# A change to a kernel

A Trainium2 kernel in raw Bass. Each change is traced through the code before it is run; then its result is given, and at the end why.

## The kernel

This version passes the check below. Parts that the changes do not touch are left out, as marked.

~~~python
from contextlib import ExitStack
import concourse.bass as bass
from concourse import mybir
ALU = mybir.AluOpType
ACT = mybir.ActivationFunctionType
AX = mybir.AxisListType
F32 = mybir.dt.float32
F16 = mybir.dt.float16
U32 = mybir.dt.uint32
P = 128
HEADS = 16
DH = 64
EPS = 1e-5
OPERAND_BITS = 10
FOLD_BITS = -13
XN_BITS = 8
PROB_BITS = 14
WF_BITS = 13
def flamingo_layer(nc, x, ctx_in, g_xattn, g_ffn, wq, wk, wv, wo, bo, ffn_w, ffn_b, logits, u, out):
    B, SQ, D = x.shape
    _, J, CD = ctx_in.shape
    ID = HEADS * DH
    HJ = HEADS * J
    NOPS = ffn_w.shape[0]
    KT = D // P
    CT = CD // P
    HP = ID // P
    BJ = B * J
    NQ = SQ // P
    NC = -(-HJ // P)
    BODY = (NC - 1) * P
    TAIL = HJ - BODY
    TH = TAIL // 2
    LOW = NC * P
    KEYS = 2 * NC * P
    assert TAIL % 2 == 0 and TAIL + TH <= P
    HB = 512 // J
    BANKS = [(h, min(h + HB, HEADS)) for h in range(0, HEADS, HB)]
    NT = B * NQ
    FIRST = 6
    LOOPS = (NT - 3 - FIRST) // B
    assert B == 4 and D == 512 and len(BANKS) == 3
    with ExitStack() as stack:
        def sb(name, shape, dt=F32):
            return stack.enter_context(nc.sbuf_tensor(name, shape, dt))
        def sem(name):
            return stack.enter_context(nc.semaphore(name))
        A_WORDS = KT * B * HJ
        VW_WORDS = KT * B * KEYS // 2
        SLOT_WORDS = B * KEYS // 2
# ... lines 51 to 57 stand in the diff
        vw = vw_arena[:, :].bitcast(F16).rearrange("p (t b c n) -> p t b c n", t=KT, b=B, n=P)
        ident = sb("ident", [P, P])
        cst = sb("cst", [P, 64])
        stats = sb("stats", [P, 64])
        pick = sb("pick", [1, 80])
        pick_idx = sb("pick_idx", [1, 8], U32)
        class Carve:
            def __init__(self, base):
                self.base, self.at = base, 0
            def take(self, words):
                self.at += words
                return self.base[:, self.at - words:self.at]
        slots_at = A_WORDS - (KT - 1) * SLOT_WORDS
        slots = big[:, slots_at:A_WORDS + SLOT_WORDS].bitcast(F16).rearrange("p (t b n) -> p t b n", t=KT, b=B)
        assert HP * D <= slots_at
        wo_split = big[:, 0:HP * D].bitcast(F16).rearrange("p (s h n) -> p s h n", s=2, h=HP)
        c = Carve(big[:, slots_at:A_WORDS])
        vT = c.take(HP * BJ).rearrange("p (h n) -> p h n", h=HP)
        ctx_raw = c.take(B * CD)[0:J, :].rearrange("p (b n) -> p b n", b=B)
        wv_raw = c.take(CT * ID).rearrange("p (k n) -> p k n", k=CT)
        wk_raw = c.take(CT * ID).rearrange("p (k n) -> p k n", k=CT)
# ... lines 79 to 93 stand in the diff
        c = Carve(arena)
        xin = c.take(2 * D).rearrange("p (r n) -> p r n", r=2)
        xn = c.take(D)
        xs = c.take(D).bitcast(F16).rearrange("p (s n) -> p s n", s=2)
        xT = c.take(D).bitcast(F16).rearrange("p (s k n) -> p s k n", s=2, k=KT)
        wf_raw = arena[:, c.at:c.at + KT * D].rearrange("p (k n) -> p k n", k=KT)
        x2n = c.take(D)
        x2s = c.take(D).bitcast(F16).rearrange("p (s n) -> p s n", s=2)
        x2T = c.take(D).bitcast(F16).rearrange("p (s k n) -> p s k n", s=2, k=KT)
        outb = c.take(2 * D).rearrange("p (r n) -> p r n", r=2)
        assert c.at <= SLOT_WORDS and 3 * D + 2 * D >= KT * D
        c.at = SLOT_WORDS
        res = c.take(4 * D).rearrange("p (r n) -> p r n", r=4)
        probs = c.take(HJ)
        ps = c.take(KEYS // 2).bitcast(F16)
        pT = c.take(KEYS // 2).bitcast(F16).rearrange("p (c n) -> p c n", n=P)
# ... lines 110 to 116 stand in the diff
        neg_half = cst[:, 40:41]
# ... lines 118 to 123 stand in the diff
        o_ps, f_ps = banks[:, 3, :], banks[:, 4, :]
        ctx_loaded, wq_loaded, wk_loaded = sem("ctx_loaded"), sem("wq_loaded"), sem("wk_loaded")
        wv_loaded = [sem(f"wv_loaded{n}") for n in range(2)]
        wo_loaded, wf_loaded, small_loaded, gates_loaded, bias_loaded = sem("wo_loaded"), sem("wf_loaded"), sem("small_loaded"), sem("gates_loaded"), sem("bias_loaded")
        ident_zero, ident_ready, diag_zeroed, pads_set = sem("ident_zero"), sem("ident_ready"), sem("diag_zeroed"), sem("pads_set")
        ctxT_done, ctxT_copied = sem("ctxT_done"), sem("ctxT_copied")
        k_done, k_copied, v_done, v_copied = sem("k_done"), sem("k_copied"), sem("v_done"), sem("v_copied")
        amax_ready, amax_shared, pow2_ready, scale_ready = sem("amax_ready"), sem("amax_shared"), sem("pow2_ready"), sem("scale_ready")
# ... lines 132 to 140 stand in the diff
        consts_set = sem("consts_set")
        x_loaded = [sem(f"x_loaded{r}") for r in range(2)]
        turn_due = sem("turn_due")
        out_stored = [sem(f"out_stored{r}") for r in range(2)]
        x_stats, x_var, ve1_ready, x_rstd, xn_ready, res_ready = (
            sem("x_stats"), sem("x_var"), sem("ve1_ready"), sem("x_rstd"), sem("xn_ready"), sem("res_ready"))
        x_hi, x_lo, xT_turned = sem("x_hi"), sem("x_lo"), sem("xT_turned")
        s_done, mx_ready, shifted, exp_done = sem("s_done"), sem("mx_ready"), sem("shifted"), sem("exp_done")
# ... lines 149 to 153 left out
        x2_hi, x2_lo, x2T_turned, f_done, out_ready = (
            sem("x2_hi"), sem("x2_lo"), sem("x2T_turned"), sem("f_done"), sem("out_ready"))
        block = stack.enter_context(nc.Block())
        def tile(q, b, lag):
            return q + (b + lag) // B, (b + lag) % B
        def valid(q):
            return not isinstance(q, int) or 0 <= q < NQ
        def nth(q, b, per=1):
            return q * (B * per) + b * per
# ... lines 163 to 169 stand in the diff
            with eng.Fori(FIRST // B, FIRST // B + LOOPS) as q:
                for n in range(B):
# ... lines 172 to 191 stand in the diff
            sp.dma_start(pick[0:1, 0:NOPS], logits.rearrange("(a n) -> a n", a=1)).then_inc(small_loaded, 16)
            sp.dma_start(pick[0:1, 8:8 + NOPS], u.rearrange("(a n) -> a n", a=1)).then_inc(small_loaded, 16)
            for n in range(2):
                cols = slice(n * ID // 2, (n + 1) * ID // 2)
                sp.dma_start(wv_raw[:, :, cols], wv.rearrange("(k p) n -> p k n", p=P)[:, :, cols]).then_inc(wv_loaded[n], 16)
            sp.dma_start(wq_raw, wq.rearrange("(k p) n -> p k n", p=P)).then_inc(wq_loaded, 16)
            sp.dma_start(wo_raw, wo.rearrange("(h p) n -> p h n", p=P)).then_inc(wo_loaded, 16)
            sp.dma_start(wk_raw, wk.rearrange("(k p) n -> p k n", p=P)).then_inc(wk_loaded, 16)
# ... lines 200 to 227 stand in the diff
                q3, b3 = tile(q, b, -3)
                ql, bl = tile(q, b, 3)
                if valid(q3):
                    sp.wait_ge(out_ready, nth(q3, b3) + 1)
                    sp.dma_start(out[b3, bass.ds(q3 * P, P), :], outb[:, b3 % 2, :]).then_inc(out_stored[b3 % 2], 16)
                if valid(q2):
                    if positive(q2, b2, 1):
                        due(f_done, nth(q2, b2))
                    due(x2_lo, nth(q2, b2) + 1)
# ... lines 237 to 250 stand in the diff
                    else:
                        sp.wait_ge(pad_zeroed, 1)
                    due(p_tail, nth(q, b) + 1)
                    due(p_lo, nth(q, b) + 1)
                    sp.dma_start_transpose(pT, ps).then_inc(pT_turned, 16)
            steps(sp, step)
            for r in range(2):
                sp.wait_ge(out_stored[r], 16 * (NT // 2))
        @block.gpsimd
        def _(pool):
# ... lines 261 to 264 left out
            pool.dma_start(gate_in[:, 0:1], g_xattn.rearrange("(a n) -> a n", a=1).to_broadcast([P, 1])).then_inc(gates_loaded, 16)
            pool.dma_start(gate_in[:, 1:2], g_ffn.rearrange("(a n) -> a n", a=1).to_broadcast([P, 1])).then_inc(gates_loaded, 16)
            nc.gpsimd.memset(neg_half, -0.5).then_inc(consts_set, 1)
# ... lines 268 to 304 stand in the diff
                q1, b1 = tile(q, b, 1)
                q2, b2 = tile(q, b, -2)
                if valid(q2):
                    pool.wait_ge(x2_var, nth(q2, b2) + 1)
                    nc.gpsimd.tensor_tensor(ve2, mv2[:, 1:2], eps, ALU.add).then_inc(ve2_ready, 1)
# ... lines 310 to 327 stand in the diff
            steps(pool, step, fill)
        @block.scalar
        def _(act):
            def context():
                for b in range(B):
                    act.wait_ge(ctxT_done, b + 1)
                    nc.scalar.copy(ctxT[:, :, b * J:(b + 1) * J],
                                   banks[:, b, 0:CT * J].rearrange("p (k n) -> p k n", k=CT)).then_inc(ctxT_copied, 1)
# ... lines 336 to 340 left out
            nc.scalar.activation(pick[0:1, 33:34], pick[0:1, 32:33], ACT.Ln).then_inc(pick_step, 1)
            nc.scalar.activation(pick[0:1, 40:48], pick[0:1, 8:16], ACT.Ln).then_inc(pick_step, 1)
            act.wait_ge(pick_step, 5)
# ... lines 344 to 401 stand in the diff
                act.wait_ge(wf_loaded, 16)
                nc.scalar.activation(wf_split[:, 0, :, :], wf_raw, ACT.Copy, scale=scl[:, WF:WF + 1]).then_inc(wf_hi, 1)
            def step(q, b):
                q1, b1 = tile(q, b, 1)
                q2, b2 = tile(q, b, -2)
                if valid(q2):
                    act.wait_ge(x2n_ready, nth(q2, b2) + 1)
                    if positive(q2, b2, 1):
                        act.wait_ge(x2T_turned, nth(q2, b2, 16))
                    nc.scalar.activation(x2s[:, 0, :], x2n, ACT.Copy, scale=2.0 ** XN_BITS).then_inc(x2_hi, 1)
                if valid(q):
# ... lines 413 to 422 stand in the diff
                        exponentials(k)
                    act.wait_ge(p_ready, nth(q, b) + 1)
                    if positive(q, b, 1):
# ... lines 426 to 428 left out
                    nc.scalar.activation(ps[:, 0:HJ], probs, ACT.Copy, scale=2.0 ** PROB_BITS).then_inc(p_hi, 1)
# ... lines 430 to 432 left out
            def exponentials(k):
                cols = slice(BANKS[k][0] * J, BANKS[k][1] * J)
# ... lines 435 to 437 left out
        def _(dve):
# ... lines 439 to 451 left out
            def largest(k, data):
                nc.vector.tensor_reduce(amax[:, k:k + 1], data, AX.XY, ALU.max, apply_absolute_value=True).then_inc(amax_ready, 1)
            def power_of_two_scale(k, bits):
                dve.wait_ge(amax_shared, k + 1)
                nc.vector.tensor_scalar(amax[:, k:k + 1], amax_all[:, k:k + 1], 1e-30, None, ALU.max).then_inc(pow2_ready, 1)
                dve.wait_ge(pow2_ready, 3 * k + 1)
                nc.vector.tensor_scalar(pow2[:, k:k + 1].bitcast(U32), amax[:, k:k + 1].bitcast(U32), 0x7F800000, None,
                                        ALU.bitwise_and).then_inc(pow2_ready, 1)
                dve.wait_ge(pow2_ready, 3 * k + 2)
# ... lines 461 to 507 stand in the diff
                dve.wait_ge(o_scale_ready, 1)
                dve.wait_ge(gate_ready, 1)
                nc.vector.tensor_tensor(o_scale, amax[:, 7:8], gates[:, 0:1], ALU.mult).then_inc(o_scale_ready, 1)
                dve.wait_ge(wf_loaded, 16)
                largest(WF, wf_raw)
                power_of_two_scale(WF, WF_BITS)
                nc.vector.scalar_tensor_tensor(out=f_scale, in0=pow2[:, WF:WF + 1], scalar=back[2], in1=gates[:, 1:2],
# ... lines 515 to 524 left out
            def step(q, b):
# ... lines 526 to 529 left out
                def maxima(k):
                    h0, h1 = BANKS[k]
                    dve.wait_ge(s_done, nth(q, b, NB) + k + 1)
                    nc.vector.reduce_max(mx[:, h0:h1], by_head(s_ps[:, k, 0:(h1 - h0) * J]), AX.X).then_inc(mx_ready, 1)
                def shift(k):
                    h0, h1 = BANKS[k]
# ... lines 536 to 540 left out
                if valid(q3):
                    dve.wait_ge(f_done, nth(q3, b3) + 1)
                    dve.wait_ge(x2b_ready, nth(q3, b3) + 1)
                    if positive(q3, b3, 2):
                        dve.wait_ge(out_stored[b3 % 2], (q3 * 2 + b3 // 2) * 16)
# ... lines 546 to 553 stand in the diff
                    dve.wait_ge(x_stats, nth(q1, b1) + 1)
# ... lines 555 to 561 stand in the diff
                    dve.wait_ge(x2_rstd, nth(q2, b2) + 1)
                    nc.vector.tensor_scalar(x2n, res[:, b2, :], mv2[:, 0:1], rstd2, ALU.subtract, ALU.mult).then_inc(x2n_ready, 1)
# ... lines 564 to 571 stand in the diff
                    dve.wait_ge(x2_hi, nth(q2, b2) + 1)
                    low(x2s[:, 1, :], x2n, 2.0 ** XN_BITS, x2s[:, 0, :]).then_inc(x2_lo, 1)
# ... lines 574 to 581 stand in the diff
                    nc.vector.reduce_sum(sums, by_head(probs), AX.X).then_inc(sum_ready, 1)
                    dve.wait_ge(sum_ready, nth(q, b) + 1)
                    nc.vector.reciprocal(rsum, sums).then_inc(rsum_ready, 1)
                    dve.wait_ge(rsum_ready, nth(q, b) + 1)
                    nc.vector.tensor_tensor(by_head(probs), by_head(probs),
                                            rsum.unsqueeze(2).to_broadcast([P, HEADS, J]), ALU.mult).then_inc(p_ready, 1)
# ... lines 588 to 598 left out
        def _(pe):
            def split_products(ps, lhs, rhs, first, last):
                for n, (l, r) in enumerate(((0, 0), (0, 1), (1, 0))):
                    mm = nc.tensor.matmul(ps, lhs(l), rhs(r), start=first and n == 0, stop=last and n == 2)
                return mm
            pe.wait_ge(ident_ready, 1)
            pe.wait_ge(ctx_loaded, 16)
            for b in range(B):
                for k in range(CT):
                    mm = nc.tensor.transpose(banks[:, b, k * J:(k + 1) * J], ctx_raw[:, b, k * P:(k + 1) * P], ident[0:J, 0:J])
                mm.then_inc(ctxT_done, 1)
            pe.wait_ge(ctxT_copied, B)
            for h in range(HP):
                if h % (HP // 2) == 0:
                    pe.wait_ge(wv_loaded[h // (HP // 2)], 16)
                for k in range(CT):
                    mm = nc.tensor.matmul(banks[:, h, 0:BJ], wv_raw[:, k, h * P:(h + 1) * P], ctxT[:, k, :],
                                          start=k == 0, stop=k == CT - 1)
# ... lines 617 to 623 stand in the diff
            pe.wait_ge(wk_loaded, 16)
            for h in range(HP):
                pe.wait_ge(wqT_lo, h + 1)
                for k in range(CT):
                    mm = nc.tensor.matmul(banks[:, h, 0:BJ], wk_raw[:, k, h * P:(h + 1) * P], ctxT[:, k, :],
# ... lines 629 to 664 stand in the diff
                if valid(q):
                    pe.wait_ge(xT_turned, nth(q, b, 16) + 16)
                    if positive(q, b, 1):
                        pe.wait_ge(shifted, nth(q, b, len(BANKS)))
# ... lines 669 to 681 stand in the diff
                        mm = split_products(o_ps, lambda s: pT[:, s * NC + ch, :], lambda s: vw[:, :, bp, s * NC + ch, :],
                                            ch == 0, False)
                    for ch in (NC - 1, 2 * NC - 1):
                        mm = nc.tensor.matmul(o_ps, pT[0:TAIL + TH, ch, :], vw[0:TAIL + TH, :, bp, ch, :],
                                              start=False, stop=ch == 2 * NC - 1)
                    mm.then_inc(o_done, 1)
                if valid(q2):
# ... lines 689 to 693 left out
                    for k in range(KT):
                        mm = split_products(f_ps, lambda s: x2T[:, s, k, :], lambda s: wf_split[:, s, k, :], k == 0, k == KT - 1)
# ... lines 696 to 715 left out
~~~

## The check

Each version is built for the chip and then run in the instruction-level simulator with its race detector on. The run must end, and the outputs must be finite and agree with the reference within bounds. A version can fail by a data race, a semaphore race, a deadlock, NaN or inf, wrong values, a read of memory that it has not written, or a refusal by the build. The simulator fills memory that was never written with NaN and refuses most reads of bytes that still belong to an earlier tile.

## Change 1, to the kernel above

~~~diff
--- before.py
+++ after.py
@@ -51,7 +51,7 @@
         DIAG_WORDS = 2 * BJ * HP
         LOOP_WORDS = SLOT_WORDS + DIAG_WORDS + HP * D
         big = sb("big", [P, A_WORDS + LOOP_WORDS])
-        a_split = big[:, 0:A_WORDS].bitcast(F16).rearrange("p (s k b n) -> p s k b n", s=2, k=KT, b=B)
+        a_split = big[:, 0:A_WORDS].bitcast(F16).rearrange("p (k s b n) -> p k s b n", s=2, k=KT, b=B)
         arena = big[:, A_WORDS:A_WORDS + LOOP_WORDS]
         wf_split = sb("wf_split", [P, 2, KT, D], F16)
         vw_arena = sb("vw_arena", [P, VW_WORDS])
@@ -79,15 +79,17 @@
         assert c.at <= (KT - 1) * SLOT_WORDS
         c = Carve(vw_arena)
         wq_raw = c.take(KT * ID).rearrange("p (k n) -> p k n", k=KT)
+        ctxT = c.take(CT * BJ).rearrange("p (k n) -> p k n", k=CT)
+        assert c.at <= SLOT_WORDS
+        c.at = SLOT_WORDS
         wo_raw = c.take(HP * D).rearrange("p (h n) -> p h n", h=HP)
-        ctxT = c.take(CT * BJ).rearrange("p (k n) -> p k n", k=CT)
         assert c.at <= (KT - 2) * SLOT_WORDS
         c.at = (KT - 2) * SLOT_WORDS
         kT = c.take(HP * BJ).rearrange("p (h n) -> p h n", h=HP)
         k_scaled = c.take(HP * BJ).rearrange("p (h n) -> p h n", h=HP)
         assert c.at <= (KT - 1) * SLOT_WORDS
         def blocks_of(words):
-            return words.bitcast(F16).rearrange("p (s h e n) -> p s h e n", s=2, h=HP, e=2)
+            return words.bitcast(F16).rearrange("p (s h b e n) -> p s h b e n", s=2, h=HP, b=B, e=2)
         v_diag = blocks_of(vw_arena[:, (KT - 1) * SLOT_WORDS:(KT - 1) * SLOT_WORDS + DIAG_WORDS])
         k_diag = blocks_of(arena[:, SLOT_WORDS:SLOT_WORDS + DIAG_WORDS])
         wqT = arena[:, SLOT_WORDS + DIAG_WORDS:LOOP_WORDS].bitcast(F16).rearrange("p (s h n) -> p s h n", s=2, h=HP)
@@ -110,7 +112,7 @@
         bias = c.take(2 * D).rearrange("p (k n) -> p k n", k=2)
         assert c.at <= LOOP_WORDS, c.at
         amax, pow2, scl = cst[:, 0:8], cst[:, 8:16], cst[:, 16:24]
-        WQ, WO, VV, KK, WF = range(5)
+        WQ, VV, WO, KK, WF = range(5)
         amax_all = cst[:, 24:32]
         exp_scale, o_scale, f_scale = cst[:, 32:33], cst[:, 33:34], cst[:, 34:35]
         gates, gate_in = cst[:, 36:38], cst[:, 38:40]
@@ -118,6 +120,7 @@
         eps = cst[:, 41:42]
         bn1, mv1, rstd1, ve1 = stats[:, 0:6], stats[:, 6:8], stats[:, 8:9], stats[:, 9:10]
         bn2, mv2, rstd2, ve2 = stats[:, 12:18], stats[:, 18:20], stats[:, 20:21], stats[:, 21:22]
+        part_max = cst[:, 60:64]
         mx, sums, rsum = stats[:, 24:40], stats[:, 40:56], cst[:, 44:60]
         banks = stack.enter_context(nc.psum_tensor("banks", [P, 8, 512], F32))
         s_ps = banks[:, 0:3, :]
@@ -132,9 +135,10 @@
         wqT_done, wqT_hi, wqT_lo = sem("wqT_done"), sem("wqT_hi"), sem("wqT_lo")
         k_hi, k_lo, v_hi, v_lo = sem("k_hi"), sem("k_lo"), sem("v_hi"), sem("v_lo")
         wo_hi, wo_scaled, wo_lo, wf_hi, wf_lo = sem("wo_hi"), sem("wo_scaled"), sem("wo_lo"), sem("wf_hi"), sem("wf_lo")
-        k_scaled_ready = sem("k_scaled_ready")
+        k_scaled_ready, v_part, k_part = sem("k_scaled_ready"), sem("v_part"), sem("k_part")
         a_done, a_hi, a_lo = sem("a_done"), sem("a_hi"), sem("a_lo")
-        vwT_done, vwT_hi, vwT_tail, vwT_lo, vw_turned = sem("vwT_done"), sem("vwT_hi"), sem("vwT_tail"), sem("vwT_lo"), [sem(f"vw_turned{t}") for t in range(KT)]
+        vwT_done, vwT_hi, vwT_tail, vwT_lo = sem("vwT_done"), sem("vwT_hi"), sem("vwT_tail"), sem("vwT_lo")
+        vw_turned, vw_turned_end = [sem(f"vw_turned{t}") for t in range(KT)], sem("vw_turned_end")
         pick_step, idx_ready, gate_ready = sem("pick_step"), sem("idx_ready"), sem("gate_ready")
         exp_scale_ready, o_scale_ready, f_scale_ready, bias_ready = (
             sem("exp_scale_ready"), sem("o_scale_ready"), sem("f_scale_ready"), sem("bias_ready"))
@@ -163,7 +167,7 @@
         def positive(q, b, back):
             return not isinstance(q, int) or q * B + b - back >= 0
         def steps(eng, step, fill=None):
-            for n in range(-1, FIRST):
+            for n in range(FIRST):
                 step(*tile(0, 0, n))
                 if n == 0 and fill:
                     fill()
@@ -172,20 +176,27 @@
                     step(*tile(q, FIRST % B, n))
             for n in range(FIRST + LOOPS * B, NT + 3):
                 step(*tile(0, 0, n))
+        PW = 2 * J
+        def half_pair(u):
+            return banks[:, u % 8, :].rearrange("p (b n) -> p b n", b=2)[:, :, 0:PW]
+        def pair_banks(h):
+            return banks[:, 2 * h % 8:2 * h % 8 + 2, :].rearrange("p g (b n) -> p (g b) n", b=2)[:, :, 0:PW]
+        def half_blocks(diag, s, h, g):
+            return diag[:, s, h, 2 * g:2 * g + 2, :, :].rearrange("p b e n -> p (b e n)")
         def low_pieces(h):
             for start, stop, to in ((0, BODY, LOW), (BODY, BODY + TH, TAIL), (BODY + TH, HJ, LOW + TAIL - TH)):
-                lo, hi = max(start, h * J), min(stop, (h + 1) * J)
+                lo, hi = max(start, h * PW), min(stop, (h + 1) * PW)
                 if lo < hi:
-                    yield lo - h * J, hi - h * J, lo + to
-        LOWS = [sum(len(list(low_pieces(g))) for g in range(h)) for h in range(HEADS + 1)]
+                    yield lo - h * PW, hi - h * PW, lo + to
+        LOWS = [sum(len(list(low_pieces(g))) for g in range(h)) for h in range(HP + 1)]
         def slot(t, cols):
             return slots[:, bass.ds(t, 1), :, cols].rearrange("p o b n -> p (o b) n")
-        def a_banks(e, k):
-            return banks[:, e * KT + k:e * KT + k + 2, :].rearrange("p k (b n) -> p (k b) n", b=B)[:, :, 0:J]
-        def a_cols(s, h, e, k):
-            return a_split[:, s, k:k + 2, :, bass.ds(h * (2 * J) + e * J, J)].rearrange("p k b n -> p (k b) n")
         def low(lo, value, scale, hi):
             return nc.vector.scalar_tensor_tensor(out=lo, in0=value, scalar=scale, in1=hi, op0=ALU.mult, op1=ALU.subtract)
+        def one_head(diag, rows, s, e):
+            return diag[rows, s, :, :, e, :].rearrange("p h b n -> p (h b) n")
+        def by_batch(data, rows):
+            return data[rows, :, :].rearrange("p h (b n) -> p (h b) n", b=B)
         @block.sync
         def _(sp):
             sp.dma_start(ctx_raw, ctx_in.rearrange("b j d -> j b d")).then_inc(ctx_loaded, 16)
@@ -200,28 +211,42 @@
             sp.wait_ge(pads_set, 1)
             sp.wait_ge(k_done, HP)
             sp.wait_ge(wqT_done, HP)
-            sp.wait_ge(wo_lo, KT)
             for t in range(KT):
                 sp.wait_ge(vwT_tail, t + 1)
-                sp.wait_ge(vwT_lo, (t + 1) * LOWS[HEADS])
+                sp.wait_ge(vwT_lo, (t + 1) * LOWS[HP])
+                if t == 1:
+                    sp.wait_ge(wo_lo, KT)
                 if t == KT - 2:
                     sp.wait_ge(k_hi, 2)
                     sp.wait_ge(k_lo, 2)
                 for b in range(B):
-                    sp.dma_start_transpose(vw[:, t, b, :, :], slots[:, t, b, :]).then_inc(vw_turned[t], 16)
-            for t in range(KT):
-                sp.wait_ge(vw_turned[t], 16 * B)
-            sp.dma_start(xin[:, 0, :], x[0, 0:P, :]).then_inc(x_loaded[0], 16)
-            sp.dma_start(xin[:, 1, :], x[1, 0:P, :]).then_inc(x_loaded[1], 16)
+                    if (t, b) == (KT - 1, 2):
+                        sp.wait_ge(vw_turned[t], 16 * b)
+                        sp.dma_start(xin[:, 0, :], x[0, 0:P, :]).then_inc(x_loaded[0], 16)
+                        sp.dma_start(xin[:, 1, :], x[1, 0:P, :]).then_inc(x_loaded[1], 16)
+                    sp.dma_start_transpose(vw[:, t, b, :, :], slots[:, t, b, :]).then_inc(
+                        vw_turned_end if t == KT - 1 and b >= 2 else vw_turned[t], 16)
+            sp.wait_ge(vw_turned_end, 16 * 2)
             sp.wait_ge(idx_ready, 1)
             op = sp.value_load(pick_idx[0:1, 0:1], min_val=0, max_val=NOPS - 1)
             sp.dma_start(wf_raw, ffn_w[bass.ds(op, 1), :, :].rearrange("o (k p) n -> p (o k) n", p=P)).then_inc(wf_loaded, 16)
-            sp.wait_ge(a_done, HEADS * KT)
-            sp.dma_start(bias[:, 0, :], bo.rearrange("(a n) -> a n", a=1).to_broadcast([P, D])).then_inc(bias_loaded, 16)
-            sp.dma_start(bias[:, 1, :], ffn_b[bass.ds(op, 1), :].to_broadcast([P, D])).then_inc(bias_loaded, 16)
             def due(semaphore, count):
                 sp.wait_ge(semaphore, count)
                 sp.sem_inc(turn_due, 1)
+            def turn_x(q1, b1):
+                due(x_lo, nth(q1, b1) + 1)
+                if positive(q1, b1, 1):
+                    due(s_done, nth(q1, b1, len(BANKS)))
+                sp.dma_start_transpose(xT.rearrange("p s k n -> p (s k) n"),
+                                       xs.rearrange("p s n -> p (s n)")).then_inc(xT_turned, 16)
+            def load_x(ql, bl):
+                sp.wait_ge(res_ready, nth(ql, bl) - 1)
+                sp.dma_start(xin[:, bl % 2, :], x[bl, bass.ds(ql * P, P), :]).then_inc(x_loaded[bl % 2], 16)
+            turn_x(0, 0)
+            sp.wait_ge(a_done, KT * HP)
+            sp.dma_start(bias[:, 0, :], bo.rearrange("(a n) -> a n", a=1).to_broadcast([P, D])).then_inc(bias_loaded, 16)
+            sp.dma_start(bias[:, 1, :], ffn_b[bass.ds(op, 1), :].to_broadcast([P, D])).then_inc(bias_loaded, 16)
+            load_x(0, 2)
             def step(q, b):
                 q1, b1 = tile(q, b, 1)
                 q2, b2 = tile(q, b, -2)
@@ -237,14 +262,9 @@
                     sp.dma_start_transpose(x2T.rearrange("p s k n -> p (s k) n"),
                                            x2s.rearrange("p s n -> p (s n)")).then_inc(x2T_turned, 16)
                 if valid(q1):
-                    due(x_lo, nth(q1, b1) + 1)
-                    if positive(q1, b1, 1):
-                        due(s_done, nth(q1, b1, len(BANKS)))
-                    sp.dma_start_transpose(xT.rearrange("p s k n -> p (s k) n"),
-                                           xs.rearrange("p s n -> p (s n)")).then_inc(xT_turned, 16)
+                    turn_x(q1, b1)
                 if valid(ql):
-                    sp.wait_ge(res_ready, nth(ql, bl) - 1)
-                    sp.dma_start(xin[:, bl % 2, :], x[bl, bass.ds(ql * P, P), :]).then_inc(x_loaded[bl % 2], 16)
+                    load_x(ql, bl)
                 if valid(q):
                     if positive(q, b, 1):
                         due(o_done, nth(q, b))
@@ -268,37 +288,53 @@
             nc.gpsimd.memset(eps, EPS).then_inc(consts_set, 1)
             pool.wait_ge(consts_set, 2)
             for diag in (v_diag, k_diag):
-                nc.gpsimd.memset(diag.rearrange("p s h e n -> p (s h e n)").bitcast(U32), 0).then_inc(diag_zeroed, 1)
+                nc.gpsimd.memset(diag.rearrange("p s h b e n -> p (s h b e n)").bitcast(U32), 0).then_inc(diag_zeroed, 1)
             def share(k):
                 pool.wait_ge(amax_ready, k + 1)
                 nc.gpsimd.partition_all_reduce(amax_all[:, k:k + 1], amax[:, k:k + 1], P,
                                                bass.bass_isa.ReduceOp.max).then_inc(amax_shared, 1)
-            for k in (WQ, WO, VV):
+            for k in (WQ, VV, WO):
                 share(k)
-            for t in range(KT):
+            def output_low(t):
                 cols = slice(t * P, (t + 1) * P)
                 pool.wait_ge(wo_hi, t + 1)
-                nc.gpsimd.tensor_tensor(wo_raw[:, :, cols], wo_raw[:, :, cols],
-                                        scl[:, WO:WO + 1].unsqueeze(2).to_broadcast([P, HP, P]), ALU.mult).then_inc(wo_scaled, 1)
-                pool.wait_ge(wo_scaled, t + 1)
                 nc.gpsimd.tensor_tensor(wo_split[:, 1, :, cols], wo_raw[:, :, cols], wo_split[:, 0, :, cols],
                                         ALU.subtract).then_inc(wo_lo, 1)
-                if t == KT - 2:
-                    pool.wait_ge(v_lo, 2)
-                    pool.wait_ge(k_done, HP)
-                    nc.gpsimd.memset(slots.rearrange("p t b (s n) -> p (t b s) n", s=2)[:, :, BODY + TAIL + TH:LOW],
-                                     0.0).then_inc(pads_set, 1)
-                    share(KK)
+            for t in range(KT // 2):
+                output_low(t)
+            pool.wait_ge(v_lo, 2)
+            pool.wait_ge(k_done, HP)
+            nc.gpsimd.memset(slots.rearrange("p t b (s n) -> p (t b s) n", s=2)[:, :, BODY + TAIL + TH:LOW], 0.0).then_inc(pads_set, 1)
+            share(KK)
             pool.wait_ge(scale_ready, KK + 1)
             nc.gpsimd.tensor_tensor(k_scaled, kT, scl[:, KK:KK + 1].unsqueeze(2).to_broadcast([P, HP, BJ]), ALU.mult).then_inc(k_scaled_ready, 1)
+            for t in range(KT // 2, KT):
+                output_low(t)
             pool.wait_ge(k_scaled_ready, 1)
             for e in range(2):
                 rows = slice(DH * e, DH * e + DH)
+                pool.wait_ge(*((wo_lo, KT) if e == 0 else (k_lo, e)))
                 pool.wait_ge(k_hi, e + 1)
-                nc.gpsimd.tensor_tensor(k_diag[rows, 1, :, e, :], k_scaled[rows, :, :], k_diag[rows, 0, :, e, :],
+                nc.gpsimd.tensor_tensor(one_head(k_diag, rows, 1, e), by_batch(k_scaled, rows), one_head(k_diag, rows, 0, e),
                                         ALU.subtract).then_inc(k_lo, 1)
-            pool.wait_ge(a_done, HEADS * KT)
+            def x_scale(q1, b1):
+                pool.wait_ge(x_var, nth(q1, b1) + 1)
+                nc.gpsimd.tensor_tensor(ve1, mv1[:, 1:2], eps, ALU.add).then_inc(ve1_ready, 1)
+                pool.wait_ge(ve1_ready, nth(q1, b1) + 1)
+                nc.gpsimd.tensor_tensor(rstd1, ve1, neg_half, ALU.pow).then_inc(x_rstd, 1)
+            def residual(q1, b1):
+                if positive(q1, b1, 4):
+                    pool.wait_ge(out_ready, nth(q1, b1) - 3)
+                nc.gpsimd.tensor_tensor(res[:, b1, :], xin[:, b1 % 2, :], bias[:, 0, :], ALU.add).then_inc(res_ready, 1)
+            pool.wait_ge(k_lo, 2)
+            x_scale(0, 0)
+            pool.wait_ge(a_done, KT * HP)
             nc.gpsimd.memset(ps.rearrange("p (s n) -> p s n", s=2)[:, :, BODY + TAIL + TH:LOW], 0.0).then_inc(pad_zeroed, 1)
+            pool.wait_ge(bias_loaded, 32)
+            for k in range(2):
+                nc.gpsimd.tensor_tensor(bias[:, k, :], bias[:, k, :], gates[:, k:k + 1].to_broadcast([P, D]), ALU.mult).then_inc(bias_ready, 1)
+            pool.wait_ge(bias_ready, 2)
+            residual(0, 0)
             def fill():
                 share(WF)
             def step(q, b):
@@ -310,18 +346,8 @@
                     pool.wait_ge(ve2_ready, nth(q2, b2) + 1)
                     nc.gpsimd.tensor_tensor(rstd2, ve2, neg_half, ALU.pow).then_inc(x2_rstd, 1)
                 if valid(q1):
-                    pool.wait_ge(x_var, nth(q1, b1) + 1)
-                    nc.gpsimd.tensor_tensor(ve1, mv1[:, 1:2], eps, ALU.add).then_inc(ve1_ready, 1)
-                    pool.wait_ge(ve1_ready, nth(q1, b1) + 1)
-                    nc.gpsimd.tensor_tensor(rstd1, ve1, neg_half, ALU.pow).then_inc(x_rstd, 1)
-                    if isinstance(q, int) and nth(q1, b1) == 0:
-                        pool.wait_ge(bias_loaded, 32)
-                        for k in range(2):
-                            nc.gpsimd.tensor_scalar(bias[:, k, :], bias[:, k, :], gates[:, k:k + 1], None, ALU.mult).then_inc(bias_ready, 1)
-                        pool.wait_ge(bias_ready, 2)
-                    if positive(q1, b1, 4):
-                        pool.wait_ge(out_ready, nth(q1, b1) - 3)
-                    nc.gpsimd.tensor_tensor(res[:, b1, :], xin[:, b1 % 2, :], bias[:, 0, :], ALU.add).then_inc(res_ready, 1)
+                    x_scale(q1, b1)
+                    residual(q1, b1)
                 if valid(q2):
                     pool.wait_ge(x2n_ready, nth(q2, b2) + 1)
                     nc.gpsimd.tensor_tensor(res[:, b2, :], res[:, b2, :], bias[:, 1, :], ALU.add).then_inc(x2b_ready, 1)
@@ -344,58 +370,68 @@
             nc.scalar.activation(pick[0:1, 48:56], pick[0:1, 40:48], ACT.Ln, scale=-1.0).then_inc(pick_step, 1)
             def blocks_high(diag, data, k, e):
                 rows = slice(DH * e, DH * e + DH)
-                return nc.scalar.activation(diag[rows, 0, :, e, :], data[rows, :, :], ACT.Copy, scale=scl[rows, k:k + 1])
-            for h in range(HP):
-                act.wait_ge(v_done, h + 1)
-                nc.scalar.copy(vT[:, h, :], banks[:, h, 0:BJ]).then_inc(v_copied, 1)
+                return nc.scalar.activation(one_head(diag, rows, 0, e), by_batch(data, rows), ACT.Copy, scale=scl[rows, k:k + 1])
+            for h in range(0, HP, 2):
+                act.wait_ge(v_done, h + 2)
+                nc.scalar.copy(vT[:, h:h + 2, :], banks[:, h:h + 2, 0:BJ]).then_inc(v_copied, 1)
             act.wait_ge(scale_ready, WQ + 1)
             def query_high(h):
                 act.wait_ge(wqT_done, h + 1)
                 nc.scalar.activation(wqT[:, 0, h, :], banks[:, h, :], ACT.Copy, scale=scl[:, WQ:WQ + 1]).then_inc(wqT_hi, 1)
             def output_high(t):
                 cols = slice(t * P, (t + 1) * P)
-                nc.scalar.activation(wo_split[:, 0, :, cols], wo_raw[:, :, cols], ACT.Copy, scale=scl[:, WO:WO + 1]).then_inc(wo_hi, 1)
-            for h in range(HP // 2):
-                query_high(h)
-            act.wait_ge(scale_ready, WO + 1)
-            act.wait_ge(wo_loaded, 16)
-            for t in range(KT // 2):
-                output_high(t)
-            for h in range(HP // 2, HP):
+                nc.scalar.activation(wo_raw[:, :, cols], wo_raw[:, :, cols], ACT.Copy, scale=scl[:, WO:WO + 1]).then_inc(wo_scaled, 1)
+                act.wait_ge(wo_scaled, t + 1)
+                nc.scalar.copy(wo_split[:, 0, :, cols], wo_raw[:, :, cols]).then_inc(wo_hi, 1)
+            def copy_k(h):
+                act.wait_ge(k_done, h + 2)
+                nc.scalar.copy(kT[:, h:h + 2, :], banks[:, h:h + 2, 0:BJ]).then_inc(k_copied, 1)
+            for h in range(HP):
                 query_high(h)
             act.wait_ge(scale_ready, VV + 1)
             act.wait_ge(diag_zeroed, 1)
             for e in range(2):
                 blocks_high(v_diag, vT, VV, e).then_inc(v_hi, 1)
+            act.wait_ge(scale_ready, WO + 1)
+            act.wait_ge(wo_loaded, 16)
+            output_high(0)
+            copy_k(0)
+            copy_k(2)
+            output_high(1)
+            copy_k(4)
+            copy_k(6)
+            def fold_v_high(t):
+                for h in range(HP):
+                    act.wait_ge(vwT_done, t * HP + (h + 1))
+                    nc.scalar.activation(slot(t, slice(h * PW, (h + 1) * PW)), pair_banks(h), ACT.Copy,
+                                         scale=2.0 ** FOLD_BITS).then_inc(vwT_hi, 1)
+                act.wait_ge(vwT_hi, t * HP + HP)
+                nc.scalar.copy(slot(t, slice(LOW + BODY, LOW + BODY + TAIL)), slot(t, slice(BODY, HJ))).then_inc(vwT_tail, 1)
+            fold_v_high(0)
             for t in range(KT // 2, KT):
                 output_high(t)
-            for h in range(HP):
-                act.wait_ge(k_done, h + 1)
-                nc.scalar.copy(kT[:, h, :], banks[:, h, 0:BJ]).then_inc(k_copied, 1)
-            def fold_v_high(t):
-                for h in range(HEADS):
-                    act.wait_ge(vwT_done, t * HEADS + (h + 1))
-                    nc.scalar.activation(slot(t, slice(h * J, (h + 1) * J)),
-                                         banks[:, h % 8, 0:BJ].rearrange("p (b n) -> p b n", b=B),
-                                         ACT.Copy, scale=2.0 ** FOLD_BITS).then_inc(vwT_hi, 1)
-                act.wait_ge(vwT_hi, t * HEADS + HEADS)
-                nc.scalar.copy(slot(t, slice(LOW + BODY, LOW + BODY + TAIL)), slot(t, slice(BODY, HJ))).then_inc(vwT_tail, 1)
+            act.wait_ge(scale_ready, KK + 1)
             act.wait_ge(diag_zeroed, 2)
-            for t in range(2):
-                fold_v_high(t)
-                act.wait_ge(scale_ready, KK + 1)
-                blocks_high(k_diag, kT, KK, t).then_inc(k_hi, 1)
+            blocks_high(k_diag, kT, KK, 0).then_inc(k_hi, 1)
+            fold_v_high(1)
+            blocks_high(k_diag, kT, KK, 1).then_inc(k_hi, 1)
             with act.Fori(2, KT) as t:
                 fold_v_high(t)
             act.wait_ge(gates_loaded, 32)
             nc.scalar.activation(gates, gate_in, ACT.Tanh).then_inc(gate_ready, 1)
-            for t in range(KT - 1):
-                act.wait_ge(vw_turned[t], 16 * B)
-            with act.Fori(0, HP) as h:
-                for e in range(2):
-                    for k in range(0, KT, 2):
-                        act.wait_ge(a_done, h * (2 * KT) + (e * KT + k + 2))
-                        nc.scalar.activation(a_cols(0, h, e, k), a_banks(e, k), ACT.Copy, scale=2.0 ** FOLD_BITS).then_inc(a_hi, 1)
+            def x_high(q1, b1):
+                act.wait_ge(xn_ready, nth(q1, b1) + 1)
+                if positive(q1, b1, 1):
+                    act.wait_ge(xT_turned, nth(q1, b1, 16))
+                nc.scalar.activation(xs[:, 0, :], xn, ACT.Copy, scale=2.0 ** XN_BITS).then_inc(x_hi, 1)
+            for k in range(KT):
+                act.wait_ge(vw_turned[min(k, KT - 2)], 16 * B)
+                for h in range(HP):
+                    act.wait_ge(a_done, k * HP + h + 1)
+                    nc.scalar.activation(a_split[:, k, 0, :, h * PW:(h + 1) * PW], pair_banks(h), ACT.Copy,
+                                         scale=2.0 ** FOLD_BITS).then_inc(a_hi, 1)
+                    if k == KT - 1 and h == HP - 3:
+                        x_high(0, 0)
             act.wait_ge(exp_scale_ready, 1)
             def fill():
                 act.wait_ge(scale_ready, WF + 1)
@@ -413,10 +449,7 @@
                     act.wait_ge(shifted, nth(q, b, len(BANKS)) + 1)
                     exponentials(0)
                 if valid(q1):
-                    act.wait_ge(xn_ready, nth(q1, b1) + 1)
-                    if positive(q1, b1, 1):
-                        act.wait_ge(xT_turned, nth(q1, b1, 16))
-                    nc.scalar.activation(xs[:, 0, :], xn, ACT.Copy, scale=2.0 ** XN_BITS).then_inc(x_hi, 1)
+                    x_high(q1, b1)
                 if valid(q):
                     for k in range(1, len(BANKS)):
                         act.wait_ge(shifted, nth(q, b, len(BANKS)) + k + 1)
@@ -461,47 +494,79 @@
                 nc.vector.tensor_scalar(pow2[:, k:k + 1], pow2[:, k:k + 1], 2.0 ** -bits, None, ALU.mult).then_inc(pow2_ready, 1)
                 dve.wait_ge(pow2_ready, 3 * k + 3)
                 nc.vector.reciprocal(scl[:, k:k + 1], pow2[:, k:k + 1]).then_inc(scale_ready, 1)
+            def part(n, data, copied, parts):
+                dve.wait_ge(copied, n + 1)
+                nc.vector.tensor_reduce(part_max[:, n:n + 1], data[:, 2 * n:2 * n + 2, :], AX.XY, ALU.max,
+                                        apply_absolute_value=True).then_inc(parts, 1)
+            def largest_part(k, parts):
+                dve.wait_ge(parts, HP // 2)
+                nc.vector.reduce_max(amax[:, k:k + 1], part_max, AX.X).then_inc(amax_ready, 1)
+            part(0, vT, v_copied, v_part)
             dve.wait_ge(wq_loaded, 16)
             largest(WQ, wq_raw)
+            part(1, vT, v_copied, v_part)
+            power_of_two_scale(WQ, OPERAND_BITS)
+            part(2, vT, v_copied, v_part)
+            part(3, vT, v_copied, v_part)
+            largest_part(VV, v_part)
+            dve.wait_ge(scale_ready, WQ + 1)
+            def query_low(h):
+                dve.wait_ge(wqT_hi, h + 1)
+                low(wqT[:, 1, h, :], banks[:, h, :], scl[:, WQ:WQ + 1], wqT[:, 0, h, :]).then_inc(wqT_lo, 1)
+            for h in range(HP // 2):
+                query_low(h)
+            power_of_two_scale(VV, OPERAND_BITS)
             dve.wait_ge(wo_loaded, 16)
             largest(WO, wo_raw)
-            power_of_two_scale(WQ, OPERAND_BITS)
-            dve.wait_ge(v_copied, HP)
-            largest(VV, vT)
+            for h in range(HP // 2, HP):
+                query_low(h)
             power_of_two_scale(WO, OPERAND_BITS)
-            dve.wait_ge(scale_ready, WQ + 1)
-            for h in range(HP):
-                if h == HP // 2:
-                    power_of_two_scale(VV, OPERAND_BITS)
-                dve.wait_ge(wqT_hi, h + 1)
-                low(wqT[:, 1, h, :], banks[:, h, :], scl[:, WQ:WQ + 1], wqT[:, 0, h, :]).then_inc(wqT_lo, 1)
             back = [2.0 ** (-FOLD_BITS - XN_BITS) * DH ** -0.5, 2.0 ** (-FOLD_BITS - PROB_BITS), 2.0 ** -XN_BITS]
             dve.wait_ge(scale_ready, VV + 1)
             for e in range(2):
                 rows = slice(DH * e, DH * e + DH)
                 dve.wait_ge(v_hi, e + 1)
-                low(v_diag[rows, 1, :, e, :], vT[rows, :, :], scl[rows, VV:VV + 1], v_diag[rows, 0, :, e, :]).then_inc(v_lo, 1)
-            dve.wait_ge(k_copied, HP)
-            largest(KK, kT)
+                low(one_head(v_diag, rows, 1, e), by_batch(vT, rows), scl[rows, VV:VV + 1], one_head(v_diag, rows, 0, e)).then_inc(v_lo, 1)
+            for n in range(HP // 2):
+                part(n, kT, k_copied, k_part)
+            largest_part(KK, k_part)
             def fold_v_low(t):
-                for h in range(HEADS):
-                    dve.wait_ge(vwT_hi, t * HEADS + (h + 1))
+                for h in range(HP):
+                    dve.wait_ge(vwT_hi, t * HP + (h + 1))
                     for lo, hi, to in low_pieces(h):
-                        low(slot(t, slice(to, to + hi - lo)),
-                            banks[:, h % 8, 0:BJ].rearrange("p (b n) -> p b n", b=B)[:, :, lo:hi], 2.0 ** FOLD_BITS,
-                            slot(t, slice(h * J + lo, h * J + hi))).then_inc(vwT_lo, 1)
+                        low(slot(t, slice(to, to + hi - lo)), pair_banks(h)[:, :, lo:hi], 2.0 ** FOLD_BITS,
+                            slot(t, slice(h * PW + lo, h * PW + hi))).then_inc(vwT_lo, 1)
             power_of_two_scale(KK, OPERAND_BITS)
             nc.vector.scalar_tensor_tensor(out=exp_scale, in0=pow2[:, KK:KK + 1], scalar=back[0], in1=pow2[:, WQ:WQ + 1],
                                            op0=ALU.mult, op1=ALU.mult).then_inc(exp_scale_ready, 1)
             with dve.Fori(0, KT) as t:
                 fold_v_low(t)
-            for t in range(KT - 1):
-                dve.wait_ge(vw_turned[t], 16 * B)
-            with dve.Fori(0, HP) as h:
-                for e in range(2):
-                    for k in range(0, KT, 2):
-                        dve.wait_ge(a_hi, h * KT + (e * (KT // 2) + k // 2 + 1))
-                        low(a_cols(1, h, e, k), a_banks(e, k), 2.0 ** FOLD_BITS, a_cols(0, h, e, k)).then_inc(a_lo, 1)
+            def x_moments(q1, b1):
+                dve.wait_ge(x_loaded[b1 % 2], (q1 * 2 + b1 // 2 + 1) * 16)
+                nc.vector.bn_stats(bn1, xin[:, b1 % 2, :]).then_inc(x_stats, 1)
+            def x_variance():
+                nc.vector.bn_aggr(mv1, bn1).then_inc(x_var, 1)
+            def x_normalized(q1, b1):
+                dve.wait_ge(x_rstd, nth(q1, b1) + 1)
+                nc.vector.tensor_scalar(xn, xin[:, b1 % 2, :], mv1[:, 0:1], rstd1, ALU.subtract, ALU.mult).then_inc(xn_ready, 1)
+            def x_low(q1, b1):
+                dve.wait_ge(x_hi, nth(q1, b1) + 1)
+                low(xs[:, 1, :], xn, 2.0 ** XN_BITS, xs[:, 0, :]).then_inc(x_lo, 1)
+            for k in range(KT):
+                dve.wait_ge(vw_turned[min(k, KT - 2)], 16 * B)
+                for h in range(HP):
+                    dve.wait_ge(a_hi, k * HP + h + 1)
+                    low(a_split[:, k, 1, :, h * PW:(h + 1) * PW], pair_banks(h), 2.0 ** FOLD_BITS,
+                        a_split[:, k, 0, :, h * PW:(h + 1) * PW]).then_inc(a_lo, 1)
+                    if k == KT - 1 and h == 1:
+                        x_moments(0, 0)
+                    if k == KT - 1 and h == 2:
+                        dve.wait_ge(x_stats, 1)
+                        x_variance()
+                    if k == KT - 1 and h == 4:
+                        x_normalized(0, 0)
+                    if k == KT - 1 and h == HP - 2:
+                        x_low(0, 0)
             def fill():
                 nc.vector.scalar_tensor_tensor(out=amax[:, 7:8], in0=pow2[:, VV:VV + 1], scalar=back[1], in1=pow2[:, WO:WO + 1],
                                                            op0=ALU.mult, op1=ALU.mult).then_inc(o_scale_ready, 1)
@@ -546,8 +611,7 @@
                     nc.vector.scalar_tensor_tensor(out=outb[:, b3 % 2, :], in0=f_ps, scalar=f_scale, in1=res[:, b3, :],
                                                    op0=ALU.mult, op1=ALU.add).then_inc(out_ready, 1)
                 if valid(q1):
-                    dve.wait_ge(x_loaded[b1 % 2], (q1 * 2 + b1 // 2 + 1) * 16)
-                    nc.vector.bn_stats(bn1, xin[:, b1 % 2, :]).then_inc(x_stats, 1)
+                    x_moments(q1, b1)
                 if valid(q2):
                     nc.vector.bn_aggr(mv2, bn2).then_inc(x2_var, 1)
                 if valid(q1):
@@ -555,7 +619,7 @@
                 if valid(q):
                     maxima(0)
                 if valid(q1):
-                    nc.vector.bn_aggr(mv1, bn1).then_inc(x_var, 1)
+                    x_variance()
                 if valid(q):
                     shift(0)
                 if valid(q2):
@@ -564,8 +628,7 @@
                 if valid(q):
                     maxima(1)
                 if valid(q1):
-                    dve.wait_ge(x_rstd, nth(q1, b1) + 1)
-                    nc.vector.tensor_scalar(xn, xin[:, b1 % 2, :], mv1[:, 0:1], rstd1, ALU.subtract, ALU.mult).then_inc(xn_ready, 1)
+                    x_normalized(q1, b1)
                 if valid(q):
                     shift(1)
                 if valid(q2):
@@ -574,8 +637,7 @@
                 if valid(q):
                     maxima(2)
                 if valid(q1):
-                    dve.wait_ge(x_hi, nth(q1, b1) + 1)
-                    low(xs[:, 1, :], xn, 2.0 ** XN_BITS, xs[:, 0, :]).then_inc(x_lo, 1)
+                    x_low(q1, b1)
                 if valid(q):
                     shift(2)
                     dve.wait_ge(exp_done, nth(q, b, NB) + NB)
@@ -617,7 +679,7 @@
                 mm.then_inc(v_done, 1)
             pe.wait_ge(wq_loaded, 16)
             for h in range(HP):
-                pe.wait_ge(v_copied, h + 1)
+                pe.wait_ge(v_copied, h // 2 + 1)
                 for k in range(KT):
                     mm = nc.tensor.transpose(banks[:, h, k * P:(k + 1) * P], wq_raw[:, k, h * P:(h + 1) * P], ident[:, :])
                 mm.then_inc(wqT_done, 1)
@@ -629,36 +691,39 @@
                                           start=k == 0, stop=k == CT - 1)
                 mm.then_inc(k_done, 1)
             pe.wait_ge(v_lo, 2)
-            pe.wait_ge(k_copied, HP)
+            pe.wait_ge(k_copied, HP // 2)
+            def fold(t, weights, blocks, freed, done):
+                for h in range(HP):
+                    freed(h)
+                    for g in range(2):
+                        mm = split_products(half_pair(2 * h + g), lambda s: weights[:, s, h, bass.ds(t * P, P)],
+                                            lambda s: half_blocks(blocks, s, h, g), True, True)
+                    mm.then_inc(done, 1)
             def fold_v(t):
+                def freed(h):
+                    if h >= 4:
+                        pe.wait_ge(vwT_lo, t * LOWS[HP] + LOWS[h - 3])
+                    elif not isinstance(t, int):
+                        pe.wait_ge(vwT_lo, t * LOWS[HP] + (LOWS[h + 5] - LOWS[HP]))
                 pe.wait_ge(wo_lo, t + 1)
-                for h in range(HEADS):
-                    if h >= 8:
-                        pe.wait_ge(vwT_lo, t * LOWS[HEADS] + LOWS[h - 7])
-                    elif not isinstance(t, int):
-                        pe.wait_ge(vwT_lo, t * LOWS[HEADS] + (LOWS[h + 9] - LOWS[HEADS]))
-                    split_products(banks[:, h % 8, 0:BJ],
-                                   lambda s: wo_split[:, s, h // 2, bass.ds(t * P, P)],
-                                   lambda s: v_diag[:, s, h // 2, h % 2, :], True, True).then_inc(vwT_done, 1)
+                fold(t, wo_split, v_diag, freed, vwT_done)
             fold_v(0)
             with pe.Fori(1, KT) as t:
                 fold_v(t)
             pe.wait_ge(k_lo, 2)
-            def fold_k(h):
-                for e in range(2):
-                    for k in range(KT):
-                        if isinstance(h, int):
-                            pe.wait_ge(vwT_lo, (KT - 1) * LOWS[HEADS] + LOWS[HEADS - 2 * KT + e * KT + k + 1])
-                        elif k % 2 == 0:
-                            pe.wait_ge(a_lo, h * KT + (e * (KT // 2) + k // 2 + 1 - KT))
-                        split_products(banks[:, e * KT + k, :].rearrange("p (b n) -> p b n", b=B)[:, :, 0:J],
-                                       lambda s: wqT[:, s, bass.ds(h, 1), k * P:(k + 1) * P].rearrange("p o n -> p (o n)"),
-                                       lambda s: k_diag[:, s, bass.ds(h, 1), e, :].rearrange("p o n -> p (o n)"),
-                                       True, True).then_inc(a_done, 1)
+            def fold_k(k):
+                def freed(h):
+                    if h >= 4:
+                        pe.wait_ge(a_lo, k * HP + (h - 3))
+                    elif not isinstance(k, int):
+                        pe.wait_ge(a_lo, k * HP + (h + 5 - HP))
+                    else:
+                        pe.wait_ge(vwT_lo, (KT - 1) * LOWS[HP] + LOWS[h + 5])
+                fold(k, wqT, k_diag, freed, a_done)
             fold_k(0)
-            with pe.Fori(1, HP) as h:
-                fold_k(h)
-            pe.wait_ge(a_lo, HEADS * KT // 2)
+            with pe.Fori(1, KT) as k:
+                fold_k(k)
+            pe.wait_ge(a_lo, KT * HP)
             def step(q, b):
                 qp, bp = tile(q, b, -1)
                 q2, b2 = tile(q, b, -2)
@@ -669,13 +734,14 @@
                     for n, (h0, h1) in enumerate(BANKS):
                         for k in range(KT):
                             mm = split_products(s_ps[:, n, 0:(h1 - h0) * J], lambda s: xT[:, s, k, :],
-                                                lambda s: a_split[:, s, k, b, h0 * J:h1 * J], k == 0, k == KT - 1)
+                                                lambda s: a_split[:, k, s, b, h0 * J:h1 * J], k == 0, k == KT - 1)
                         mm.then_inc(s_done, 1)
                 if valid(qp):
                     pe.wait_ge(pT_turned, nth(qp, bp, 16) + 16)
                     if not positive(qp, bp, 1):
                         for t in range(KT):
-                            pe.wait_ge(vw_turned[t], 16 * B)
+                            pe.wait_ge(vw_turned[t], 16 * (B if t < KT - 1 else 2))
+                        pe.wait_ge(vw_turned_end, 16 * 2)
                     if positive(qp, bp, 1):
                         pe.wait_ge(x2_ready, nth(qp, bp))
                     for ch in range(NC - 1):
~~~

### Trace

1. The hunks in order.
- `a_split` becomes k-major, `(k s b n)`.
- `ctxT` moves behind `wq_raw`; `wo_raw` starts at `SLOT_WORDS`; the diag blocks gain a batch axis.
- `VV` and `WO` swap numbers; `part_max = cst[:, 60:64]` is new.
- New semaphores `v_part`, `k_part`, `vw_turned_end`.
- `steps` starts at 0. Helpers `half_pair`, `pair_banks`, `half_blocks` put a head pair in two PSUM banks.
- SP: the `wo_lo` wait moves to t==1, the x loads go between transposes, and `turn_x(0, 0)` and `load_x(0, 2)` form a prologue.
- Pool: shares reordered, `output_low` split up, x and residual prologue.
- ACT: `wo` scaled in place, copies in pairs, k-outer folding, early `x_high`.
- DVE: maxima in parts, early x work.
- PE: `fold` over pairs; new index order in the score matmul.

2. Sizes. ID=1024, HP=8, KT=4. Three score banks put J in 65 to 85. The assertion `HP * D <= slots_at` needs 256J - 12*128*NC >= 4096, and `TAIL + TH <= P` must also hold; together they leave J=76, 77 or 82 to 85. So NC is 10 or 11 and `SLOT_WORDS` is 5120 or 5632. Does `assert c.at <= SLOT_WORDS` after `ctxT` hold? It needs 4096 + CT*4J: for J=77, CT=2 gives 4712 and CT=3 gives 5020, but CT=4 gives 5328, over 5120; for J=84, CT=4 gives 5440, under 5632. The shape of `ctx_in` is not printed, so this remains a small open risk. `wo_raw` ends at SLOT+4096, below 2*SLOT.

3. Fold shapes. `half_pair(2h+g)` is bank (2h+g)%8 as two runs of 2J at offsets 0 and 256; 2J <= 170 fits. `half_blocks` gives 2*2*J contiguous columns, matching the output. `pair_banks(h)` orders rows as (g b), batch 2g+b, and column e*J+n is head 2h+e, so `h*PW` lands in head order. Each bank holds one group with `start=True`; the Trainium skill's PSUM page says such a start clears the bank's written bits, and no second group is open there. Diagonal zeros come from the memset over all 64J words, and `one_head` fills (h b) with mergeable steps 8J and 2J.

4. PSUM reuse in `fold_v`. h=4 waits for `LOWS[1]`, so h=0 is fully evacuated from banks 0 and 1; h=7 waits for `LOWS[4]`. With t=1, h=0 the count is LOWS[8]+LOWS[5]-LOWS[8], meaning h=4 of t=0; h=3 asks for all of t=0. For `fold_k(0)`, h=0 asks 3*LOWS[8]+LOWS[5]. For k=1, h=0 `a_lo` must reach 5, and h=7 must see 12. Each matches one `a_lo` per pair. Before t=0, `k_copied` reaches 4, one per two banks, equal to HP//2. DVE reads a bank only after `vwT_hi` or `a_hi`, so ACT and DVE do not meet in it.

5. Scale order. DVE raises `amax_ready` for WQ, VV, WO, KK; Pool shares in that order; `power_of_two_scale` runs in it too, so `3 * k` counts and `scale_ready` agree with the new numbering. `part_max` is written four times before `largest_part` reads; the k parts overwrite it after DVE has waited on `amax_shared` for VV, which follows that read. Columns 60:64 lie beyond `rsum` at 44:60.

6. `wo`. ACT scales columns in place, waits `wo_scaled`, copies high, then Pool subtracts after `wo_hi`. Can this deadlock? `fold_v(0)` needs `wo_lo` 1, from Pool's `output_low(0)`, which ACT's `output_high(0)` feeds. Pool's KK share needs DVE's k parts, and ACT issues all k copies before `fold_v_high(0)`. DVE then enters `fold_v_low`, PE moves on, and ACT reaches `output_high(2)`, which feeds `wo_lo` 3. No cycle. `scl` for WO is computed after `largest(WO, wo_raw)` finished.

7. `vw_arena` overwrites. Transposes of t=0 land on `wq_raw` and `ctxT`: `wqT_done` and `k_done` at 8 close that. At t=1 `wo_raw` is hit: `wo_lo` at KT closes it. At t=2, `kT` and `k_scaled` are guarded by `k_hi` and `k_lo`. At t=3, `v_diag`: `vwT_tail` 4 implies all folds are done.

8. `a_split` over the slots. With J=77 a chunk is 4928 words and `slots_at` is 4352. Chunk 0 ends inside slot 0, chunk 1 ends at 9856 in slot 1 (9472 to 14592), chunk 2 ends at 14784 in slot 2, and chunk 3 at 19712, slot 2's end. The waits on `vw_turned[min(k, KT - 2)]` accumulate slots 0, then 1, then 2. At J=85 the chunk ends 5440, 10880, 16320 also fall in slots 0, 1, 2. `wo_split` under chunk 0 is finished once `a_done` is 1, since PE matmuls complete in order.

9. Early x. Does xin overwrite slot 3 while it is being transposed? SP waits `vw_turned[3]` at 32, which is both DMAs of b=0,1 in full; the other two use `vw_turned_end`, so no count is ambiguous. Batches 0 and 1 cover words 0 to 2560 at NC=10. xin ends at 1024, xn at 1536, xs at 2048, and xT at 2560. DVE's xn write follows `x_loaded[0]`, hence that SP wait; ACT's xs follows `xn_ready`. `wf_raw`, from 2560, and xT follow `vw_turned_end` at 32.

10. Early x chain at k=3. DVE moments after h=1, variance after h=2, Pool `x_scale`, DVE `x_normalized` after h=4, ACT `x_high` after its h=5, DVE `x_low` after h=6. ACT at h=5 needs DVE only through h=4, already fed; DVE at h=6 needs ACT's h=6, issued after `x_high`. No ring. SP's `turn_x(0, 0)` needs `x_lo` 1, then `a_done` 32, bias, then `load_x(0, 2)` waits `res_ready` 1; Pool gives it after the bias. `x_lo` also closes the DVE read of xin slot 0 before that reload.

11. Prologue against the old step -1: that step had q1=(0,0) and ql=(0,2), both now done outside. `res` and the `ps` pad overlay `k_diag` and `wqT`, written after `a_done` 32. `gates` precede them because `a_done` 32 needs `a_lo` 28, thus `a_hi` after Tanh in ACT's strict FIFO. The bias multiply uses an SBUF broadcast on Pool, not PSUM. PE waits 32 on `vw_turned[3]`, 64 on the rest, and 32 on the end semaphore.

12. Weighing: nothing traced fails. The riskiest access is the xin load into slot 3 between transposes, closed by `sp.wait_ge(vw_turned[t], 16 * b)`. What remains is the arena assertion, whose CT is not printed. The forecast is a pass.

Verdict before the run: it passes the check (chance of passing: 83 in 100).

### Result

The version passed the check.

## Why change 1 passed

A near version failed with a data race:

~~~text
RaceCondition: Serialization hazard (Pool instruction with Q7 core 4 reading SBUF partitions 64-79 then Pool instruction with Q7 core 0 reading SBUF partitions 64-79): the earlier instruction is Pool instruction #27 and engine Pool is only synchronized with Pool instructions through #25 when the current instruction issues; two Q7 cores both reading, or both writing, the same 16 SBUF partitions at the same time can corrupt data and hang the Pool engine (seen on trn2 hardware). Make the Pool engine wait for the earlier instruction's completion before it issues the current one.
Earlier instruction:
[cut]
~~~

From that version to this one:

~~~diff
--- before.py
+++ after.py
@@ -314,4 +314,5 @@
             for e in range(2):
                 rows = slice(DH * e, DH * e + DH)
+                pool.wait_ge(*((wo_lo, KT) if e == 0 else (k_lo, e)))
                 pool.wait_ge(k_hi, e + 1)
                 nc.gpsimd.tensor_tensor(one_head(k_diag, rows, 1, e), by_batch(k_scaled, rows), one_head(k_diag, rows, 0, e),
@@ -326,4 +327,5 @@
                     pool.wait_ge(out_ready, nth(q1, b1) - 3)
                 nc.gpsimd.tensor_tensor(res[:, b1, :], xin[:, b1 % 2, :], bias[:, 0, :], ALU.add).then_inc(res_ready, 1)
+            pool.wait_ge(k_lo, 2)
             x_scale(0, 0)
             pool.wait_ge(a_done, KT * HP)
~~~

The easiest place to break was the order between Pool instructions that start at partition 64 and their full-width neighbours. In `rows = slice(DH * e, DH * e + DH)` the e=1 subtraction starts at partition 64. Q7 cores count from the operand's start, so core 0 works on partitions 64-79 there, while core 4 works on them in an instruction starting at 0.

The message states the deciding rule: two cores both reading, or both writing, the same 16 partitions can corrupt data and hang the Pool engine, so Pool must wait for the earlier completion. The GPSIMD page adds that consecutive Pool instructions are no barrier between cores.

The change now puts `output_low(t)`, full width, after `k_scaled` and before the two subtractions, and `x_scale(0, 0)`, full width, after them. The passing version waits `wo_lo` at KT before e=0, `k_lo` at 1 before e=1, and `k_lo` at 2 before `x_scale`.

The near version lacks these. Its message has core 4 reading first and core 0 second, which fits the last `output_low` followed by the e=1 subtraction: likely this pair, since #27 is not tied to a line. A conflict of e=1 with `x_scale` would show the cores the other way round; not run separately.

On a chip. No chip run of this version is shown, and a pass in the simulator leaves that open.

The trace in hindsight. The forecast was right, but the trace never examined the hazard that the near version hit. Step 12 names the xin load into slot 3 as riskiest; the Pool waits on `wo_lo` and `k_lo` were passed over, and step 10 looked for rings and at the reload of xin, not at this order.

Step 2's list of J holds on recount: J=81 has HJ=1296, NC=11, TAIL=16 and TAIL+TH=24, but 256*81-12*128*11=3840 is under 4096, so it drops out; J=76 gives 19456-15360=4096 and holds. Step 11 is wrong in one detail that does not change its conclusion: `res` and `ps` overlay `k_diag` alone, not `wqT`, since at J=77 `ps` ends 4560 words past `SLOT_WORDS` and `k_diag` 4928 words past it.

Step 2's doubt about the `ctxT` assertion, left open because CT is not printed, is settled: the kernel built and passed.

To carry over. When Pool work is reordered around instructions that start at partition 64, check for each neighbouring full-width instruction on both sides that a wait or an explicit drain on Pool covers the completion of the earlier of the two before the later one issues, even where no data passes between them.
